# A change to a kernel

A Trainium2 kernel in Tile for eight cores. Each change is traced through the code before it is run; then its result is given, and at the end why.

## The inputs

From the reference program:

~~~python
kernel_name = 'mk_seq_preln_d1_jaxref_r8_6539bb'
~~~

The reference program's inputs, by name, type and shape, before any split over the cores:

~~~text
L0_attn_hidden_states: bfloat16 [8, 512, 128]
L0_attn_norm_w: bfloat16 [128]
L0_attn_in_proj_w: bfloat16 [128, 5152]
L0_attn_conv_w: bfloat16 [3072, 4]
L0_attn_conv_b: bfloat16 [3072]
L0_attn_dt_bias: bfloat16 [32]
L0_attn_A_log: bfloat16 [32]
L0_attn_D: bfloat16 [32]
L0_attn_gate_norm_w: bfloat16 [2048]
L0_attn_out_proj_w: bfloat16 [2048, 128]
L0_ffn_ln1_g: bfloat16 [128]
L0_ffn_ln1_b: bfloat16 [128]
L0_ffn_w1: bfloat16 [512, 128]
L0_ffn_b1: bfloat16 [512]
L0_ffn_ln2_g: bfloat16 [512]
L0_ffn_ln2_b: bfloat16 [512]
L0_ffn_w2: bfloat16 [128, 512]
L0_ffn_b2: bfloat16 [128]
~~~

## The kernel

This version passes the check below. Parts that the changes do not touch are left out, as marked.

~~~python
import numpy as np
import ml_dtypes
import concourse.bass as bass
import concourse.tile as tile
from concourse import mybir
F32 = mybir.dt.float32
BF16 = mybir.dt.bfloat16
ACT = mybir.ActivationFunctionType
OP = mybir.AluOpType
AX = mybir.AxisListType
EPS = 1e-5
NCH = 4
# ... lines 13 to 15 left out
CLAMP = -80.0
LNMIN = 2.0 ** -63
def input_shard_spec():
    return {"L0_attn_hidden_states": (("core_a", "core_b", "hbm"), None, None)}
def _consts():
# ... lines 21 to 28 left out
    for h in range(32):
        for q in range(3):
            rd[(h % 16) * 3 + q, h, :] = 1.0
    rd[48:112] = ((t[None, None, :] // 2) == np.arange(64)[:, None, None])
    ident = np.eye(128, dtype=np.float32)
    causal = (t[:, None] <= t[None, :]).astype(np.float32)
    misc = np.concatenate([ident, causal, np.ones((128, 128), np.float32)], axis=1)
    return ld.reshape(76, 1024).astype(bf), rd.reshape(112, 4096).astype(bf), misc.astype(bf)
def bcast(ap, axis, n):
    a = ap.unsqueeze(axis)
    s = list(a.shape)
    s[axis] = n
    return a.to_broadcast(s)
def kernel(tc, ins, outs):
    nc = tc.nc
    V, S, G, T, SY = nc.vector, nc.scalar, nc.gpsimd, nc.tensor, nc.sync
    out = outs[0]
    c_ld, c_rd, c_misc = _consts()
    d_ld = nc.inline_tensor(c_ld, name="c_ld")
    d_rd = nc.inline_tensor(c_rd, name="c_rd")
    d_misc = nc.inline_tensor(c_misc, name="c_misc")
    P = "L0_attn_"
    Fp = "L0_ffn_"
    x_d = ins[P + "hidden_states"]
    win = ins[P + "in_proj_w"]
    with tc.sbuf_pool(name="w", bufs=1) as wp, tc.sbuf_pool(name="k", bufs=2) as kp, \
# ... lines 55 to 61 stand in the diff
        def psD(shape, dt=F32, name="bankD"):
            return pD.tile(shape, dt, tag="bankD", name=name)
        def psM(shape, dt=F32, name="bankM"):
            return pM.tile(shape, dt, tag="bankM", name=name)
        mhalf = wp.tile([128, 8], F32, name="mhalf")
        V.memset(mhalf[:], -0.5)
        econ = wp.tile([128, 1], F32, name="econ")
        V.memset(econ[:], float(np.e))
        warm = wp.tile([128, 1], F32, name="warm")
        V.memset(warm[:], 1.0)
        def rsqrt(ap):
            G.tensor_tensor(out=ap, in0=ap, in1=mhalf[:, 0:ap.shape[1]], op=OP.pow)
        def table(func):
            S.activation(out=warm[:], in_=warm[:], func=func)
        def after(a, b):
            tc.add_manual_dep(a.ins, b.ins.name, mybir.DependencyInfo(mybir.DependencyClass.NoSync,
                              mybir.DependencyReason.DATA), reason="opens the bank")
        xb = wp.tile([128, NCH, 128], BF16, name="xb")
        SY.dma_start(out=xb[:], in_=x_d[0].rearrange("(c p) d -> p c d", p=128))
        t1 = ep.tile([24, 128, 4], BF16, name="t1")
        S.dma_start(out=t1[:], in_=ins[P + "conv_w"][:].rearrange("(j p) k -> j p k", p=128))
        misc = wp.tile([128, 3, 128], BF16, name="misc")
        SY.dma_start(out=misc[:], in_=d_misc[:].rearrange("p (a b) -> p a b", a=3))
        ident, causal, ones = misc[:, 0, :], misc[:, 1, :], misc[:, 2, :]
        table(ACT.Sqrt)
        nwc = wp.tile([128, 1], BF16, name="nwc")
        S.dma_start(out=nwc[:], in_=ins[P + "norm_w"][:].unsqueeze(1))
        Wbc = ep.tile([128, 1056], BF16, name="Wbc")
        SY.dma_start(out=Wbc[:], in_=win[:, 4096:5152])
        Wz = ep.tile([128, 2048], BF16, name="Wz")
        SY.dma_start(out=Wz[:], in_=win[:, 0:2048])
        pr2 = ep.tile([2, 4, 32], BF16, name="pr2")
        G.dma_start(out=pr2[0:1], in_=ins[P + "dt_bias"][:].partition_broadcast(4).unsqueeze(0))
        G.dma_start(out=pr2[1:2], in_=ins[P + "A_log"][:].partition_broadcast(4).unsqueeze(0))
        pr = ep.tile([64, 128], BF16, name="pr")
        V.memset(pr[:], 0.0)
        G.dma_start(out=pr[0:24, :], in_=ins[P + "conv_b"][:].rearrange("(j p) -> j p", p=128))
        dsm = ep.tile([64, 2], BF16, name="dsm")
        G.dma_start(out=dsm[32:48, :], in_=ins[P + "D"][:].rearrange("(a b) -> a b", b=2))
        G.dma_start(out=pr[48:64, :], in_=ins[P + "gate_norm_w"][:].rearrange("(j p) -> j p", p=128))
# ... lines 102 to 110 stand in the diff
            SY.dma_start(out=Wks[i][:].rearrange("p j k c -> p (j k c)"),
                         in_=cw_dr[i * 8:i * 8 + 8, :].rearrange("j x -> (j x)").partition_broadcast(128))
        def prep(j0, n):
# ... lines 114 to 128 stand in the diff
            V.bn_stats(out=st[:, c, :], in_=xb[:, c, :])
        for c in range(NCH):
            V.bn_aggr(out=mv[:, c, :], in_=st[:, c, :])
# ... lines 132 to 141 stand in the diff
                            op0=OP.subtract, op1=OP.mult)
        xnT = ep.tile([128, 516], BF16, name="xnT")
        V.memset(xnT[:, 0:3], 0.0)
        xtp = psA([128, NCH, 128], BF16, "xtp")
# ... lines 146 to 210 stand in the diff
        pf = wp.tile([128, 14], F32, name="pf")
        pfb = wp.tile([128, 14], BF16, name="pfb")
        b1c, l1g, l1b = pf[:, 0:4], pf[:, 12:13], pf[:, 13:14]
        def params():
            V.tensor_copy(out=pr[32:48, :].rearrange("a (b p) -> a b p", b=2), in_=bcast(dsm[32:48, :], 2, 64))
            prp = psM([128, 64], BF16, "prp")
            T.transpose(prp[:], pr[:], ident[0:64, 0:64])
            V.tensor_copy(out=pc[:], in_=prp[:])
            V.tensor_copy(out=pcb[:], in_=prp[:])
            G.tensor_tensor(out=diagD[:], in0=bcast(ident, 1, 16), in1=bcast(pcb[:, 32:48], 2, 128), op=OP.mult)
            G.tensor_tensor(out=wo[:], in0=wo[:], in1=bcast(pcb[:, 48:64], 2, 128), op=OP.mult)
        def ffn_params():
            prp = psM([128, 14], BF16, "prpf")
            T.transpose(prp[:], prf[:], ident[0:14, 0:14])
            V.tensor_copy(out=pf[:], in_=prp[:])
            V.tensor_copy(out=pfb[:], in_=prp[:])
        rsqrt(r1[:])
        diagD = wp.tile([128, 16, 128], BF16, name="diagD")
        base = wp.tile([128, NCH, 128], F32, name="base")
        for c in range(NCH):
            G.tensor_scalar(out=base[:, c, :], in0=xb[:, c, :], scalar1=mv[:, c, 0:1], scalar2=r1[:, c:c + 1],
                            op0=OP.subtract, op1=OP.mult)
        G.tensor_tensor(out=base[:], in0=base[:], in1=xb[:], op=OP.add)
# ... lines 234 to 245 stand in the diff
            S.activation(out=sz[:, j, :], in_=acc[:], func=ACT.Silu)
        Gms, E2s, decs, btoks, xtoks, xws, Hs = {}, {}, {}, {}, {}, {}, {}
        L3 = wp.tile([128, 8, 4, 128], BF16, name="L3")
        Ls = [Wks[2], Wks[0], Wks[1], L3]
        E23 = wp.tile([128, 2048], BF16, name="E23")
        E2t = {1: Wz, 2: E23, 3: Wx}
        wdec = wp.tile([128, 128], BF16, name="wdec")
        def toks(c):
            return slice(c * 128, (c + 1) * 128)
        def scores(c):
            tok = toks(c)
            Gm = wp.tile([128, 4, 2, 128], BF16, name=f"Gm{c}")
            gp = [psD([128, 4, 128], F32, "gp") for _ in range(2)]
            for g2 in range(4):
                for par in range(2):
                    r = slice(par * 64, par * 64 + 64)
                    T.matmul(gp[par][:, g2, :], lhsT=bct[r, g2, tok], rhs=bct[r, 4 + g2, tok], start=True, stop=True)
            for par in range(2):
                V.tensor_tensor(out=Gm[:, :, par, :], in0=gp[par][:], in1=bcast(causal, 1, 4), op=OP.mult)
            Gms[c] = Gm
            if c < NCH - 1:
                btok = wp.tile([128, 512], BF16, name=f"btok{c}")
                bp = psM([128, 4, 128], BF16, "bp")
                for g2 in range(4):
                    T.transpose(bp[:, g2, :], bct[:, g2, tok], ident)
                V.tensor_copy(out=btok[:], in_=bp[:].rearrange("p a b -> p (a b)"))
                btoks[c] = btok
        def xtok_(c, b):
            if b == 0:
                xtoks[c] = wp.tile([128, 2048], BF16, name=f"xtok{c}")
            tp = psM([128, 8, 128], BF16, "tpx")
            for j in range(8):
                T.transpose(tp[:, j, :], xT[:, b * 8 + j, toks(c)], ident)
            V.tensor_copy(out=xtoks[c][:, b * 1024:(b + 1) * 1024], in_=tp[:].rearrange("p a b -> p (a b)"))
        def ends():
            wps = psM([128, 128], F32, "wps")
            T.transpose(wps[:], wl[:], identf[:])
            V.tensor_copy(out=wdec[:], in_=wps[:])
        def load_e2(c):
            src = ec_dr[c * 32:c * 32 + 32, :].rearrange("(g r h) t -> r g (h t)", r=2, h=4)
            for par in range(2):
                SY.dma_start(out=E2t[c][par * 64:par * 64 + 64, :].rearrange("p (g x) -> p g x", g=4),
                             in_=src[par].partition_broadcast(64))
            E2s[c] = E2t[c][:].rearrange("p (g h t) -> p g h t", g=4, h=4)
        def ct(c):
            dec = wp.tile([128, 4, 4, 1], F32, name=f"dec{c}")
            G.tensor_copy(out=dec[:], in_=E2s[c][:, :, :, 127:128])
            decs[c] = dec
            G.tensor_tensor(out=E2s[c], in0=E2s[c], in1=bcast(bct[:, 4:8, toks(c)], 2, 4), op=OP.mult)
        def xw_(c, b):
            if b == 0:
                xws[c] = wp.tile([128, 32, 64], BF16, name=f"xw{c}")
# ... lines 298 to 309 stand in the diff
            Hn = wp.tile([128, 4, 4, 64], BF16, name=f"H{c}")
            if c > 0:
                Hd = wp.tile([128, 4, 4, 64], F32, name="Hd")
                G.tensor_tensor(out=Hd[:], in0=Hs[c - 1][:], in1=decs[c][:].to_broadcast([128, 4, 4, 64]), op=OP.mult)
            for b in range(2):
                sp = psM([128, 2, 4, 64], F32, "sp")
                for k in range(2):
                    for par in range(2):
                        g = 2 * (b * 2 + k) + par
                        T.matmul(sp[par * 64:par * 64 + 64, k].rearrange("p a b -> p (a b)"),
                                 lhsT=btoks[c][:, g * 64:(g + 1) * 64],
                                 rhs=xw[:, 4 * g:4 * g + 4, :].rearrange("p a b -> p (a b)"), start=True, stop=True)
                bs = slice(b * 2, b * 2 + 2)
                if c == 0:
                    S.copy(out=Hn[:, bs], in_=sp[:])
                else:
# ... lines 326 to 332 stand in the diff
            for i in range(2):
                for par in range(2):
                    g = 4 * q + 2 * i + par
                    for b in range(2):
                        j = 2 * g + b
                        mm = T.matmul(yps[par][:, i, b, :], lhsT=diagD[:, j, :], rhs=xT[:, j, tok],
                                      start=(i == 0 and b == 0), stop=False, skip_group_check=True)
                        if i == 0 and b == 0:
                            opener[par] = mm
                        else:
                            after(mm, opener[par])
            for i in range(2):
                for par in range(2):
                    g = 4 * q + 2 * i + par
                    for hh in range(4):
                        h = 4 * g + hh
                        o = slice((hh % 2) * 64, (hh % 2) * 64 + 64)
                        T.matmul(yps[par][o, i, hh // 2, :], lhsT=xtoks[c][:, h * 64:(h + 1) * 64], rhs=Ls[c][:, g, hh, :],
                                 start=False, stop=(c == 0), skip_group_check=True)
            if c > 0:
                for i in range(2):
                    for hh in range(4):
                        for par in range(2):
                            g2 = 2 * q + i
                            r = slice(par * 64, par * 64 + 64)
# ... lines 358 to 366 stand in the diff
                V.tensor_tensor(out=szv[:, q, :, par, :, tok], in0=src, in1=szv[:, q, :, par, :, tok], op=OP.mult)
        gsqs, rgs, x1s, hTs, ges, f1s = {}, {}, {}, {}, {}, {}
# ... lines 369 to 374 stand in the diff
                    T.matmul(ssp[:, g:g + 1], lhsT=gsq[:, 2 * g + b, :], rhs=ones[:, 0:1], start=(b == 0), stop=(b == 1))
            rg = kp.tile([128, 4], F32, tag=f"rg{hf}", name="rg")
# ... lines 377 to 406 stand in the diff
            hT = kp.tile([128, 128], BF16, tag="hT", name="hT")
            V.tensor_scalar(out=hT[:], in0=unp[:], scalar1=l1g, scalar2=l1b, op0=OP.mult, op1=OP.add)
# ... lines 409 to 437 stand in the diff
        G.memset(epsc[:], EPS)
        onesf = ep.tile([128, 128], F32, name="onesf")
# ... lines 440 to 445 stand in the diff
        scs = ep.tile([128, 2], F32, name="scs")
        terns = []
        w1T = wp.tile([128, 4, 128], BF16, name="w1T")
        w2T = ep.tile([128, 4, 128], BF16, name="w2T")
        w2c = wp.tile([128, 4, 132], BF16, name="w2c")
        w2g = ep.tile([128, 4, 128], BF16, name="w2g")
        bias2 = wp.tile([128, 128], F32, name="bias2")
        def ffn_scales():
            for i, src in enumerate((w1s[:].rearrange("p j d -> p (j d)"), w2s[:])):
                V.tensor_reduce(out=asum[:, i:i + 1], in_=src, axis=AX.X, op=OP.add, apply_absolute_value=True)
        def ffn_means():
            mp = psM([128, 2], F32, "mp")
# ... lines 458 to 463 stand in the diff
                neg = ep.tile([128, 512], BF16, name=f"neg{i}")
                V.tensor_scalar(out=pos[:], in0=src, scalar1=scs[:, i:i + 1], scalar2=0.5, op0=OP.mult, op1=OP.is_gt)
                V.tensor_scalar(out=neg[:], in0=src, scalar1=scs[:, i:i + 1], scalar2=-0.5, op0=OP.mult, op1=OP.is_lt)
                V.tensor_tensor(out=pos[:], in0=pos[:], in1=neg[:], op=OP.subtract)
                terns.append(pos)
        def ffn_transpose():
            for q_, dst in zip(terns, (w1T, w2T)):
                tp = psM([128, 4, 128], BF16, "tp")
                for j in range(4):
                    T.transpose(tp[:, j, :], q_[:, j * 128:(j + 1) * 128], ident)
                V.tensor_copy(out=dst[:], in_=tp[:])
            V.tensor_tensor(out=w2g[:], in0=w2T[:], in1=bcast(pfb[:, 4:8], 2, 128), op=OP.mult)
        def ffn_center():
            cs2 = psM([128, 128], F32, "cs2")
            for j in range(4):
                T.matmul(cs2[:], lhsT=ones, rhs=w2g[:, j, :], start=(j == 0), stop=(j == 3))
            V.scalar_tensor_tensor(out=w2c[:, :, 0:128], in0=bcast(cs2[:], 1, 4), scalar=-1.0 / 512.0, in1=w2g[:],
                                   op0=OP.mult, op1=OP.add)
            G.memset(w2c[:, :, 128:129], 1.0)
            bps = psM([1, 128], F32, "bps")
            for j in range(4):
                T.matmul(bps[:], lhsT=pfb[:, 8 + j:9 + j], rhs=w2T[:, j, :], start=(j == 0), stop=(j == 3))
            brow = ep.tile([1, 128], F32, name="brow")
            V.scalar_tensor_tensor(out=brow[:], in0=bps[:], scalar=m2[0:1, :], in1=b2row[:], op0=OP.mult, op1=OP.add)
            return brow
        def ffn_bias(brow):
# ... lines 490 to 608 stand in the diff
~~~

## The check

Each version is built for the chip and then run in the instruction-level simulator with its race detector on. The run must end, and the outputs must be finite and agree with the reference within bounds. A version can fail by a data race, a semaphore race, a deadlock, NaN or inf, wrong values, a read of memory that it has not written, or a refusal by the build. The simulator fills memory that was never written with NaN and refuses most reads of bytes that still belong to an earlier tile. Tile gives a tile its slot at its first write; tiles of one tag take their slots in the order in which the code first writes them, while other ready work may be reordered; a deadlock over slots is found when the kernel is built.

## Change 1, to the kernel above

~~~diff
--- before.py
+++ after.py
@@ -55,7 +55,7 @@
             tc.psum_pool(name="psA", bufs=4) as pA, tc.psum_pool(name="psD", bufs=2) as pD, \
             tc.psum_pool(name="psM", bufs=2) as pM, \
             tc.tile_pool(name="dr", bufs=1, space=bass.MemoryType.DRAM) as dp, \
-            tc.manual_schedule(engines={mybir.EngineType.Activation, mybir.EngineType.PE}):
+            tc.manual_schedule(engines={mybir.EngineType.Activation, mybir.EngineType.PE, mybir.EngineType.DVE}):
         ep = wp
         def psA(shape, dt=F32, name="bankA"):
             return pA.tile(shape, dt, tag="bankA", name=name)
@@ -102,9 +102,7 @@
         rst = ep.tile([128, 128], BF16, name="rst")
         V.memset(rst[:], 1.0)
         t1k = ep.tile([24, 4, 128], BF16, name="t1k")
-        V.tensor_copy(out=t1k[:], in_=t1[:].rearrange("j p k -> j k p"))
         cw_dr = dp.tile([24, 512], BF16, name="cw_dr")
-        SY.dma_start(out=cw_dr[:], in_=t1k[:].rearrange("j k p -> j (k p)"))
         Wks = [ep.tile([128, 8, 4, 128], BF16, name=f"Wk{i}") for i in range(3)]
         Wx = ep.tile([128, 2048], BF16, name="Wx")
         def load_cw(i):
@@ -114,15 +112,9 @@
             wsrc = Wbc[:, (j0 - 16) * 128:(j0 - 16 + n) * 128] if j0 >= 16 else Wx[:, j0 * 128:(j0 + n) * 128]
             wk = Wks[j0 // 8][:, j0 % 8:j0 % 8 + n]
             V.tensor_tensor(out=wk, in0=wk, in1=bcast(wsrc.rearrange("p (j c) -> p j c", j=n), 2, 4), op=OP.mult)
-        load_cw(2)
         SY.dma_start(out=Wx[:], in_=win[:, 2048:4096])
-        load_cw(0)
-        load_cw(1)
         RD = wp.tile([124, 4096], BF16, name="RD")
         LD = wp.tile([124, 2, 512], BF16, name="LD")
-        SY.dma_start(out=RD[0:48, :], in_=d_rd[0:48, :])
-        SY.dma_start(out=RD[60:124, :], in_=d_rd[48:112, :])
-        SY.dma_start(out=LD[48:124, :, :], in_=d_ld[:].rearrange("p (a b) -> p a b", a=2))
         st = wp.tile([128, NCH, 6], F32, name="st")
         mv = wp.tile([128, NCH, 2], F32, name="mv")
         for c in range(NCH):
@@ -132,10 +124,16 @@
         r2 = wp.tile([128, NCH], F32, name="r2")
         V.tensor_scalar(out=r2[:], in0=mv[:, :, 1], scalar1=1.0 + EPS, scalar2=EPS * EPS, op0=OP.mult, op1=OP.add)
         S.activation(out=r2[:], in_=r2[:], func=ACT.Sqrt)
-        table(ACT.Softplus)
+        table(ACT.Silu)
+        V.tensor_copy(out=t1k[:], in_=t1[:].rearrange("j p k -> j k p"))
         V.reciprocal(out=r2[:], in_=r2[:])
-        r1 = wp.tile([128, NCH], F32, name="r1")
-        V.tensor_scalar(out=r1[:], in0=mv[:, :, 1], scalar1=EPS, scalar2=None, op0=OP.add)
+        SY.dma_start(out=cw_dr[:], in_=t1k[:].rearrange("j k p -> j (k p)"))
+        load_cw(2)
+        load_cw(0)
+        load_cw(1)
+        SY.dma_start(out=RD[0:48, :], in_=d_rd[0:48, :])
+        SY.dma_start(out=RD[60:124, :], in_=d_rd[48:112, :])
+        SY.dma_start(out=LD[48:124, :, :], in_=d_ld[:].rearrange("p (a b) -> p a b", a=2))
         xn = ep.tile([128, NCH, 128], BF16, name="xn")
         for c in range(NCH):
             V.tensor_scalar(out=xn[:, c, :], in0=xb[:, c, :], scalar1=mv[:, c, 0:1], scalar2=r2[:, c:c + 1],
@@ -146,65 +144,72 @@
         for c in range(NCH):
             T.transpose(xtp[:, c, :], xn[:, c, :], ident)
         V.tensor_scalar(out=xnT[:, 3:515], in0=xtp[:].rearrange("p c t -> p (c t)"), scalar1=nwc[:], scalar2=None, op0=OP.mult)
-        dtp = psA([128, 128], F32, "dtp")
+        dtp = psM([128, 128], F32, "dtp")
         for c in range(NCH):
             T.matmul(dtp[c * 32:c * 32 + 32, :], lhsT=Wbc[:, 1024:1056], rhs=xnT[:, 3 + 128 * c:131 + 128 * c],
                      start=True, stop=True)
         pr2p = psM([128, 2], BF16, "pr2p")
         T.transpose(pr2p[:], pr2[:].rearrange("a c h -> a (c h)"), ident[0:2, 0:2])
+        r1 = wp.tile([128, NCH], F32, name="r1")
+        V.tensor_scalar(out=r1[:], in0=mv[:, :, 1], scalar1=EPS, scalar2=None, op0=OP.add)
         dtb = ep.tile([128, 1], F32, name="dtb")
         V.tensor_copy(out=dtb[:], in_=pr2p[:, 0:1])
         aneg = ep.tile([128, 1], F32, name="aneg")
         V.tensor_scalar(out=aneg[:], in0=pr2p[:, 1:2], scalar1=88.0, scalar2=-88.0, op0=OP.min, op1=OP.max)
         G.tensor_tensor(out=aneg[:], in0=econ[:], in1=aneg[:], op=OP.pow)
-        V.tensor_scalar(out=aneg[:], in0=aneg[:], scalar1=-1.0, scalar2=None, op0=OP.mult)
         dt = ep.tile([128, 128], F32, name="dt")
-        S.activation(out=dt[:], in_=dtp[:], func=ACT.Softplus, bias=dtb[:])
-        table(ACT.Ln)
         lnd = ep.tile([128, 128], F32, name="lnd")
-        V.tensor_scalar(out=lnd[:], in0=dt[:], scalar1=LNMIN, scalar2=None, op0=OP.max)
-        S.activation(out=lnd[:], in_=lnd[:], func=ACT.Ln)
-        table(ACT.Exp)
-        V.tensor_scalar(out=dt[:], in0=dt[:], scalar1=aneg[:], scalar2=CLAMP, op0=OP.mult, op1=OP.max)
         ca = ep.tile([128, 2, 128], F32, name="ca")
-        V.tensor_tensor_scan(out=ca[:, 0, :], data0=rst[:], data1=dt[:], initial=0.0, op0=OP.mult, op1=OP.add)
-        V.tensor_tensor(out=ca[:, 1, :], in0=lnd[:], in1=ca[:, 0, :], op=OP.subtract)
         wl = ep.tile([128, 128], F32, name="wl")
-        V.tensor_scalar(out=wl[:], in0=ca[:, 1, :], scalar1=ca[:, 0, 127:128], scalar2=None, op0=OP.add)
         ec = ep.tile([128, 128], BF16, name="ec")
-        S.activation(out=ec[:], in_=ca[:, 0, :], func=ACT.Exp)
-        S.activation(out=wl[:], in_=wl[:], func=ACT.Exp)
-        table(ACT.Silu)
         ec_dr = dp.tile([128, 128], BF16, name="ec_dr")
-        SY.dma_start(out=ec_dr[:], in_=ec[:])
         pcs = ep.tile([128, 3, 2, 128], BF16, name="pcs")
-        V.tensor_copy(out=pcs[:, 0], in_=ca[:])
-        V.tensor_tensor(out=ca[:], in0=ca[:], in1=pcs[:, 0], op=OP.subtract)
-        V.tensor_copy(out=pcs[:, 1], in_=ca[:])
-        V.tensor_tensor(out=pcs[:, 2], in0=ca[:], in1=pcs[:, 1], op=OP.subtract)
         c_dr = dp.tile([128, 3, 128], BF16, name="c_dr")
         a_dr = dp.tile([128, 3, 128], BF16, name="a_dr")
-        SY.dma_start(out=c_dr[:], in_=pcs[:, :, 0, :])
-        SY.dma_start(out=a_dr[:], in_=pcs[:, :, 1, :])
-        for c in range(NCH):
-            hs = slice(c * 32, c * 32 + 32)
-            SY.dma_start(out=RD[48 + 3 * c:51 + 3 * c, :].rearrange("q (h t) -> q h t", h=32),
-                         in_=c_dr[hs].rearrange("h q t -> q h t"))
-            SY.dma_start(out=LD[0:48, :, c * 128:c * 128 + 128], in_=a_dr[hs].rearrange("(f h) q t -> (h q) f t", f=2))
+        def dt_a():
+            table(ACT.Softplus)
+            S.activation(out=dt[:], in_=dtp[:], func=ACT.Softplus, bias=dtb[:])
+            table(ACT.Ln)
+            V.tensor_scalar(out=aneg[:], in0=aneg[:], scalar1=-1.0, scalar2=None, op0=OP.mult)
+            V.tensor_scalar(out=lnd[:], in0=dt[:], scalar1=LNMIN, scalar2=None, op0=OP.max)
+            V.tensor_scalar(out=dt[:], in0=dt[:], scalar1=aneg[:], scalar2=CLAMP, op0=OP.mult, op1=OP.max)
+            V.tensor_tensor_scan(out=ca[:, 0, :], data0=rst[:], data1=dt[:], initial=0.0, op0=OP.mult, op1=OP.add)
+            S.activation(out=lnd[:], in_=lnd[:], func=ACT.Ln)
+            table(ACT.Exp)
+        def dt_b():
+            V.tensor_tensor(out=ca[:, 1, :], in0=lnd[:], in1=ca[:, 0, :], op=OP.subtract)
+            V.tensor_scalar(out=wl[:], in0=ca[:, 1, :], scalar1=ca[:, 0, 127:128], scalar2=None, op0=OP.add)
+            S.activation(out=ec[:], in_=ca[:, 0, :], func=ACT.Exp)
+            S.activation(out=wl[:], in_=wl[:], func=ACT.Exp)
+            table(ACT.Silu)
+            SY.dma_start(out=ec_dr[:], in_=ec[:])
+            V.tensor_copy(out=pcs[:, 0], in_=ca[:])
+            V.tensor_tensor(out=ca[:], in0=ca[:], in1=pcs[:, 0], op=OP.subtract)
+            V.tensor_copy(out=pcs[:, 1], in_=ca[:])
+            V.tensor_tensor(out=pcs[:, 2], in0=ca[:], in1=pcs[:, 1], op=OP.subtract)
+            SY.dma_start(out=c_dr[:], in_=pcs[:, :, 0, :])
+            SY.dma_start(out=a_dr[:], in_=pcs[:, :, 1, :])
+            for c in range(NCH):
+                hs = slice(c * 32, c * 32 + 32)
+                SY.dma_start(out=RD[48 + 3 * c:51 + 3 * c, :].rearrange("q (h t) -> q h t", h=32),
+                             in_=c_dr[hs].rearrange("h q t -> q h t"))
+                SY.dma_start(out=LD[0:48, :, c * 128:c * 128 + 128], in_=a_dr[hs].rearrange("(f h) q t -> (h q) f t", f=2))
         w1s = ep.tile([128, 4, 128], BF16, name="w1s")
         SY.dma_start(out=w1s[:], in_=ins[Fp + "w1"][:].rearrange("(j p) d -> p j d", p=128))
         w2s = ep.tile([128, 512], BF16, name="w2s")
         SY.dma_start(out=w2s[:], in_=ins[Fp + "w2"][:])
+        wo = wp.tile([128, 16, 128], BF16, name="wo")
+        SY.dma_start(out=wo[:], in_=ins[P + "out_proj_w"][:].rearrange("(j p) d -> p j d", p=128))
         prf = ep.tile([14, 128], BF16, name="prf")
         SY.dma_start(out=prf[0:4, :], in_=ins[Fp + "b1"][:].rearrange("(j p) -> j p", p=128))
         SY.dma_start(out=prf[4:8, :], in_=ins[Fp + "ln2_g"][:].rearrange("(j p) -> j p", p=128))
         SY.dma_start(out=prf[8:12, :], in_=ins[Fp + "ln2_b"][:].rearrange("(j p) -> j p", p=128))
         SY.dma_start(out=prf[12:13, :], in_=ins[Fp + "ln1_g"][:].unsqueeze(0))
         SY.dma_start(out=prf[13:14, :], in_=ins[Fp + "ln1_b"][:].unsqueeze(0))
+        b1r = ep.tile([1, 512], BF16, name="b1r")
+        SY.dma_start(out=b1r[:], in_=ins[Fp + "b1"][:].unsqueeze(0))
         b2row = wp.tile([1, 128], BF16, name="b2row")
         SY.dma_start(out=b2row[:], in_=ins[Fp + "b2"][:].unsqueeze(0))
-        wo = wp.tile([128, 16, 128], BF16, name="wo")
-        SY.dma_start(out=wo[:], in_=ins[P + "out_proj_w"][:].rearrange("(j p) d -> p j d", p=128))
         pc = wp.tile([128, 64], F32, name="pc")
         pcb = wp.tile([128, 64], BF16, name="pcb")
         conv_b = pc[:, 0:24]
@@ -234,12 +239,16 @@
         xT = wp.tile([128, 16, 512], BF16, name="xT")
         bct = wp.tile([128, 8, 512], BF16, name="bct")
         sz = wp.tile([128, 16, 512], BF16, name="sz")
-        def conv_block(j):
-            acc = psA([128, 512], F32, "conv")
+        def conv_mm(j, pool=None):
+            acc = (pool or psA)([128, 512], F32, "conv")
             for k in range(4):
                 T.matmul(acc[:], lhsT=Wks[j // 8][:, j % 8, k, :], rhs=xnT[:, k:k + 512], start=(k == 0), stop=(k == 3))
+            return acc
+        def conv_act(j, acc):
             dst = xT[:, j, :] if j < 16 else bct[:, j - 16, :]
             S.activation(out=dst, in_=acc[:], func=ACT.Silu, bias=conv_b[:, j:j + 1])
+        def conv_block(j):
+            conv_act(j, conv_mm(j))
         def z_block(j):
             acc = psA([128, 512], F32, "zp")
             T.matmul(acc[:], lhsT=Wz[:, j * 128:(j + 1) * 128], rhs=xnT[:, 3:515], start=True, stop=True)
@@ -298,12 +307,13 @@
             h = slice(b * 16, b * 16 + 16)
             G.tensor_tensor(out=xws[c][:, h], in0=xtoks[c][:, b * 1024:(b + 1) * 1024].rearrange("p (h d) -> p h d", h=16),
                             in1=bcast(wdec[:, c * 32 + b * 16:c * 32 + b * 16 + 16], 2, 64), op=OP.mult)
-        def decay(c, k):
-            L = Ls[c]
+        def decay_exp(c, k):
             for g in range(2 * k, 2 * k + 2):
                 dps = psD([128, 512], F32, "dps")
                 T.matmul(dps[:], lhsT=LD[:, g // 4, toks(c)], rhs=RD[:, g * 512:(g + 1) * 512], start=True, stop=True)
-                S.activation(out=L[:, g].rearrange("p a b -> p (a b)"), in_=dps[:], func=ACT.Exp)
+                S.activation(out=Ls[c][:, g].rearrange("p a b -> p (a b)"), in_=dps[:], func=ACT.Exp)
+        def decay_mul(c, k):
+            L = Ls[c]
             V.tensor_tensor(out=L[:, 2 * k:2 * k + 2], in0=L[:, 2 * k:2 * k + 2], in1=bcast(Gms[c][:, k], 2, 4), op=OP.mult)
         def state(c):
             xw = xws[c]
@@ -326,7 +336,8 @@
                     V.tensor_tensor(out=Hn[:, bs], in0=Hd[:, bs], in1=sp[:], op=OP.add)
             Hs[c] = Hn
         szv = sz[:].rearrange("p (q i r b) t -> p q i r b t", q=2, i=2, r=2)
-        def out_half(c, q):
+        ypss = {}
+        def out_mm(c, q):
             tok = toks(c)
             yps = [psA([128, 2, 2, 128], F32, "yps") for _ in range(2)]
             opener = [None, None]
@@ -358,9 +369,12 @@
                             o = slice((hh % 2) * 64, (hh % 2) * 64 + 64)
                             T.matmul(yps[par][o, i, hh // 2, :], lhsT=Hs[c - 1][r, g2, hh, :], rhs=E2s[c][r, g2, hh, :],
                                      start=False, stop=True, skip_group_check=True)
+            ypss[c, q] = yps
+        def out_mul(c, q):
+            tok = toks(c)
             for par in range(2):
-                src = yps[par][:]
-                if c == 2:
+                src = ypss[c, q][par][:]
+                if c == 2 or (c == 3 and par == 1):
                     yb = kp.tile([128, 2, 2, 128], BF16, tag="yb", name="yb")
                     S.copy(out=yb[:], in_=src)
                     src = yb[:]
@@ -369,6 +383,9 @@
         def square(c, hf):
             gsq = Ls[c][:, 4 * hf:4 * hf + 2].rearrange("p a b t -> p (a b) t")
             S.activation(out=gsq, in_=sz[:, 8 * hf:8 * hf + 8, toks(c)], func=ACT.Square)
+            gsqs[c, hf] = gsq
+        def sums(c, hf):
+            gsq = gsqs[c, hf]
             ssp = psM([128, 4], F32, "ssp")
             for g in range(4):
                 for b in range(2):
@@ -377,30 +394,37 @@
             V.tensor_scalar(out=rg[:], in0=ssp[:], scalar1=1.0 / 256.0, scalar2=EPS, op0=OP.mult, op1=OP.add)
             rsqrt(rg[:])
             rgs[c, hf] = rg
-        def project(c, hf):
-            if hf == 0:
-                x1s[c] = kp.tile([128, 128], F32, tag="x1", name="x1")
-            x1 = x1s[c]
-            op_ = psA([128, 4, 128], F32, "op")
+        ops = {}
+        def proj_mm(c, hf):
+            op_ = psD([128, 4, 128], F32, "op")
             for k in range(4):
                 for b in range(2):
                     j = 8 * hf + 2 * k + b
                     T.matmul(op_[:, k, :], lhsT=sz[:, j, toks(c)], rhs=wo[:, j, :], start=(b == 0), stop=(b == 1))
+            ops[c, hf] = op_
+        def proj_acc(c, hf):
+            if hf == 0:
+                x1s[c] = kp.tile([128, 128], F32, tag="x1", name="x1")
+            x1 = x1s[c]
             for k in range(4):
                 prev = base[:, c, :] if (hf, k) == (0, 0) else x1[:]
-                V.scalar_tensor_tensor(out=x1[:], in0=op_[:, k, :], scalar=rgs[c, hf][:, k:k + 1], in1=prev, op0=OP.mult, op1=OP.add)
-            if hf == 1:
-                s6 = kp.tile([128, 6], F32, tag="s6", name="s6")
-                m2v = kp.tile([128, 2], F32, tag="m2v", name="m2v")
-                V.bn_stats(out=s6[:], in_=x1[:])
-                V.bn_aggr(out=m2v[:], in_=s6[:])
-                rr = kp.tile([128, 1], F32, tag="rr", name="rr")
-                V.tensor_scalar(out=rr[:], in0=m2v[:, 1:2], scalar1=1.0 + EPS, scalar2=EPS * EPS, op0=OP.mult, op1=OP.add)
-                rsqrt(rr[:])
-                un = kp.tile([128, 128], BF16, tag="un", name="un")
-                V.tensor_scalar(out=un[:], in0=x1[:], scalar1=m2v[:, 0:1], scalar2=rr[:], op0=OP.subtract, op1=OP.mult)
-                G.tensor_tensor(out=x1[:], in0=x1[:], in1=bias2[:], op=OP.add)
-                f1s[c] = un
+                V.scalar_tensor_tensor(out=x1[:], in0=ops[c, hf][:, k, :], scalar=rgs[c, hf][:, k:k + 1], in1=prev, op0=OP.mult, op1=OP.add)
+        def norm(c):
+            x1 = x1s[c]
+            s6 = kp.tile([128, 6], F32, tag="s6", name="s6")
+            m2v = kp.tile([128, 2], F32, tag="m2v", name="m2v")
+            V.bn_stats(out=s6[:], in_=x1[:])
+            V.bn_aggr(out=m2v[:], in_=s6[:])
+            rr = kp.tile([128, 1], F32, tag="rr", name="rr")
+            V.tensor_scalar(out=rr[:], in0=m2v[:, 1:2], scalar1=1.0 + EPS, scalar2=EPS * EPS, op0=OP.mult, op1=OP.add)
+            rsqrt(rr[:])
+            f1s[c] = m2v, rr
+        def norm2(c):
+            m2v, rr = f1s[c]
+            un = kp.tile([128, 128], BF16, tag="un", name="un")
+            V.tensor_scalar(out=un[:], in0=x1s[c][:], scalar1=m2v[:, 0:1], scalar2=rr[:], op0=OP.subtract, op1=OP.mult)
+            G.tensor_tensor(out=x1s[c][:], in0=x1s[c][:], in1=bias2[:], op=OP.add)
+            f1s[c] = un
         def ffn_a(c):
             unp = psM([128, 128], BF16, "unp")
             T.transpose(unp[:], f1s[c][:], ident)
@@ -409,29 +433,41 @@
             hTs[c] = hT
         def ffn_b(c):
             f1 = psD([128, 4, 128], F32, "f1")
+            first = None
             for j in range(4):
-                T.matmul(f1[:, j, :], lhsT=w1T[:, j, :], rhs=hTs[c][:], start=True, stop=True)
+                mm = T.matmul(f1[:, j, :], lhsT=b1t[:, j * 128:(j + 1) * 128], rhs=ones, start=(j == 0), stop=False,
+                              skip_group_check=True)
+                if j == 0:
+                    first = mm
+                else:
+                    after(mm, first)
+            for j in range(4):
+                T.matmul(f1[:, j, :], lhsT=w1T[:, j, :], rhs=hTs[c][:], start=False, stop=True, skip_group_check=True)
             ge = kp.tile([128, 4, 128], BF16, tag="ge", name="ge")
-            for j in range(4):
-                S.activation(out=ge[:, j, :], in_=f1[:, j, :], func=ACT.Gelu, bias=b1c[:, j:j + 1], scale=m1)
+            S.activation(out=ge[:], in_=f1[:], func=ACT.Gelu, scale=m1)
+            ges[c] = ge
+        def ffn_sq(c):
+            ge = ges[c]
             ge2 = kp.tile([128, 4, 128], BF16, tag="ge2", name="ge2")
             E = V if c == NCH - 1 else G
-            for hf in range(2):
-                E.tensor_tensor(out=ge2[:, 2 * hf:2 * hf + 2], in0=ge[:, 2 * hf:2 * hf + 2], in1=ge[:, 2 * hf:2 * hf + 2], op=OP.mult)
-            ges[c] = ge, ge2
-        def ffn_c(c, mine):
-            ge, ge2 = ges[c]
+            E.tensor_tensor(out=ge2[:], in0=ge[:], in1=ge[:], op=OP.mult)
             f2 = psD([128, 160], F32, "f2")
             for j in range(4):
                 T.matmul(f2[:, 0:129], lhsT=ge[:, j, :], rhs=w2c[:, j, 0:129], start=(j == 0), stop=(j == 3))
+            ges[c] = ge2, f2
+        def ffn_c(c, mine):
+            ge2, f2 = ges[c]
+            mean = kp.tile([128, 4], F32, tag="mean", name="mean")
+            V.tensor_scalar(out=mean[:, 0:1], in0=f2[:, 128:129], scalar1=1.0 / 512.0, scalar2=None, op0=OP.mult)
+            V.scalar_tensor_tensor(out=mean[:, 1:2], in0=mean[:, 0:1], scalar=mean[:, 0:1], in1=epsc[:], op0=OP.mult, op1=OP.subtract)
             f2s = psM([128, 2], F32, "f2s")
             for j in range(4):
                 T.matmul(f2s[:, 0:1], lhsT=ge2[:, j, :], rhs=ones[:, 0:1], start=(j == 0), stop=(j == 3))
-            mean = kp.tile([128, 4], F32, tag="mean", name="mean")
-            V.tensor_scalar(out=mean[:, 0:1], in0=f2[:, 128:129], scalar1=1.0 / 512.0, scalar2=None, op0=OP.mult)
-            V.scalar_tensor_tensor(out=mean[:, 1:2], in0=mean[:, 0:1], scalar=mean[:, 0:1], in1=epsc[:], op0=OP.mult, op1=OP.subtract)
             V.scalar_tensor_tensor(out=mean[:, 2:3], in0=f2s[:, 0:1], scalar=1.0 / 512.0, in1=mean[:, 1:2], op0=OP.mult, op1=OP.subtract)
             rsqrt(mean[:, 2:3])
+            ges[c] = mean, f2
+        def ffn_d(c, mine):
+            mean, f2 = ges[c]
             V.tensor_scalar(out=mean[:, 3:4], in0=mean[:, 2:3], scalar1=m2, scalar2=None, op0=OP.mult)
             V.scalar_tensor_tensor(out=mine, in0=f2[:, 0:128], scalar=mean[:, 3:4], in1=x1s[c][:], op0=OP.mult, op1=OP.add)
         epsc = wp.tile([128, 1], F32, name="epsc")
@@ -440,6 +476,8 @@
         G.memset(onesf[:], 1.0)
         identf = ep.tile([128, 128], F32, name="identf")
         G.tensor_copy(out=identf[:], in_=ident)
+        b1t = wp.tile([128, 512], BF16, name="b1t")
+        G.memset(b1t[:], 0.0)
         asum = ep.tile([128, 2], F32, name="asum")
         mns = wp.tile([128, 2], F32, name="mns")
         m1, m2 = mns[:, 0:1], mns[:, 1:2]
@@ -458,6 +496,10 @@
             T.matmul(mp[:], lhsT=onesf[:], rhs=asum[:], start=True, stop=True)
             V.tensor_scalar(out=mns[:], in0=mp[:], scalar1=1.0 / 65536.0, scalar2=1e-5, op0=OP.mult, op1=OP.max)
             V.reciprocal(out=scs[:], in_=mns[:])
+            b1f = ep.tile([1, 512], F32, name="b1f")
+            V.tensor_scalar(out=b1f[:], in0=b1r[:], scalar1=scs[0:1, 0:1], scalar2=None, op0=OP.mult)
+            V.tensor_copy(out=b1t[0:1, :], in_=b1f[:])
+            V.tensor_tensor(out=b1t[32:33, :], in0=b1f[:], in1=b1t[0:1, :], op=OP.subtract)
         def ffn_tern():
             for i, src in enumerate((w1s[:].rearrange("p j d -> p (j d)"), w2s[:])):
                 pos = ep.tile([128, 512], BF16, name=f"pos{i}")
@@ -490,119 +532,190 @@
             bb = psM([128, 128], F32, "bb")
             T.matmul(bb[:], lhsT=onesf[0:1, :], rhs=brow[:], start=True, stop=True)
             V.tensor_copy(out=bias2[:], in_=bb[:])
-        for j in range(4):
-            z_block(j)
-        ends()
-        for j in range(4, 8):
+        for j in range(16):
             z_block(j)
         params()
+        dt_a()
         prep(16, 4)
         prep(20, 4)
-        for i in range(8):
-            z_block(8 + i)
-            conv_block(16 + i)
+        accs = {}
+        for i in range(6):
+            accs[16 + i] = conv_mm(16 + i, psA if i < 4 else psD)
+        dt_b()
+        for i in range(6):
+            conv_act(16 + i, accs[16 + i])
+        prep(0, 4)
+        conv_block(22)
+        conv_block(23)
+        ends()
+        prep(4, 4)
         for c in range(1, 3):
             load_e2(c)
-        prep(0, 4)
-        prep(4, 4)
-        conv_block(0)
-        conv_block(1)
-        scores(0)
-        conv_block(2)
-        scores(1)
-        ct(1)
+        ffn_params()
+        for j in range(3):
+            conv_block(j)
+        ffn_scales()
         prep(8, 4)
         conv_block(3)
-        ffn_scales()
+        scores(0)
+        ct(1)
+        conv_block(4)
+        scores(1)
+        ffn_means()
+        conv_block(5)
         scores(2)
-        conv_block(4)
+        prep(12, 4)
+        conv_block(6)
         scores(3)
-        ffn_params()
-        prep(12, 4)
-        conv_block(5)
-        ffn_means()
-        conv_block(6)
+        load_e2(3)
         ffn_tern()
         conv_block(7)
-        load_e2(3)
-        for k in range(4):
-            decay(0, k)
-            conv_block(8 + k)
+        accs[8] = conv_mm(8)
+        decay_exp(0, 0)
+        accs[9] = conv_mm(9)
+        decay_exp(0, 1)
+        xtok_(0, 0)
+        decay_exp(0, 2)
+        decay_mul(0, 0)
+        xtok_(1, 0)
+        decay_exp(0, 3)
+        decay_mul(0, 1)
+        xtok_(2, 0)
+        decay_mul(0, 2)
+        decay_exp(1, 0)
+        xtok_(3, 0)
+        decay_mul(0, 3)
+        decay_exp(1, 1)
+        for c in range(3):
+            xw_(c, 0)
+        ct(2)
+        out_mm(0, 0)
+        decay_exp(1, 2)
+        decay_mul(1, 0)
+        decay_mul(1, 1)
+        decay_exp(1, 3)
+        out_mul(0, 0)
+        ct(3)
         ffn_transpose()
-        for k in range(4):
-            xtok_(k, 0)
-            decay(1, k)
-            if k < 3:
-                xw_(k, 0)
+        decay_mul(1, 2)
+        decay_mul(1, 3)
+        conv_act(8, accs[8])
+        conv_act(9, accs[9])
+        conv_block(10)
+        conv_block(11)
         brow = ffn_center()
-        ct(2)
         for j in range(12, 16):
             conv_block(j)
-        ct(3)
+        square(0, 0)
         ffn_bias(brow)
         mines = [wp.tile([128, 128], BF16, name=f"mine{c}") for c in range(NCH)]
         every = [wp.tile([128, 8, 128], BF16, name=f"every{c}") for c in range(NCH)]
-        out_half(0, 0)
+        decay_exp(2, 0)
         xtok_(0, 1)
         xw_(0, 1)
-        decay(2, 0)
+        decay_exp(2, 1)
         xtok_(1, 1)
         xw_(1, 1)
-        decay(2, 1)
+        decay_mul(2, 0)
+        out_mm(0, 1)
         xtok_(2, 1)
         xw_(2, 1)
-        decay(2, 2)
+        decay_exp(2, 2)
+        decay_mul(2, 1)
+        out_mul(0, 1)
         xtok_(3, 1)
-        out_half(0, 1)
-        decay(2, 3)
+        decay_exp(2, 3)
         state(0)
-        decay(3, 0)
-        square(0, 0)
-        out_half(1, 0)
-        decay(3, 1)
+        decay_mul(2, 2)
+        decay_exp(3, 0)
+        decay_mul(2, 3)
+        out_mm(1, 0)
+        decay_exp(3, 1)
+        out_mul(1, 0)
+        sums(0, 0)
+        decay_mul(3, 0)
         square(0, 1)
-        project(0, 0)
-        out_half(1, 1)
-        decay(3, 2)
-        project(0, 1)
         state(1)
-        decay(3, 3)
+        decay_exp(3, 2)
+        out_mm(1, 1)
+        decay_mul(3, 1)
+        decay_exp(3, 3)
+        out_mul(1, 1)
+        square(1, 0)
+        sums(0, 1)
+        decay_mul(3, 2)
+        state(2)
+        square(1, 1)
         table(ACT.Gelu)
         with tc.collective(replica_groups=[list(range(8))], shared_outs=[e[:] for e in every], sems=NCH) as cc:
             def send(c):
                 inc = cc.remote_dma_broadcast_einops(every[c][:], mines[c][:], remote_sem=cc.sems[c], repeat="R p f -> S p R f")
                 cc.wait_inc(cc.sems[c], inc, acquire=[every[c][:]])
                 SY.dma_start(out=out[:, c * 128:(c + 1) * 128, :].rearrange("r p d -> p r d"), in_=every[c][:])
-            square(1, 0)
-            out_half(2, 0)
+            proj_mm(0, 0)
+            proj_acc(0, 0)
+            decay_mul(3, 3)
+            out_mm(2, 0)
+            proj_mm(0, 1)
+            out_mul(2, 0)
+            proj_acc(0, 1)
+            sums(1, 0)
+            norm(0)
+            out_mm(2, 1)
+            proj_mm(1, 0)
+            square(2, 0)
+            norm2(0)
+            out_mul(2, 1)
+            sums(1, 1)
             ffn_a(0)
-            square(1, 1)
-            project(1, 0)
+            proj_acc(1, 0)
+            out_mm(3, 0)
+            square(2, 1)
+            proj_mm(1, 1)
+            sums(2, 0)
+            out_mul(3, 0)
+            proj_acc(1, 1)
             ffn_b(0)
-            out_half(2, 1)
-            project(1, 1)
-            state(2)
+            norm(1)
+            out_mm(3, 1)
+            square(3, 0)
+            norm2(1)
+            ffn_sq(0)
+            sums(2, 1)
+            out_mul(3, 1)
+            ffn_a(1)
             ffn_c(0, mines[0][:])
+            proj_mm(2, 0)
+            square(3, 1)
+            sums(3, 0)
+            proj_acc(2, 0)
+            ffn_d(0, mines[0][:])
             send(0)
-            square(2, 0)
-            out_half(3, 0)
-            ffn_a(1)
-            square(2, 1)
-            project(2, 0)
+            proj_mm(2, 1)
+            sums(3, 1)
+            proj_acc(2, 1)
             ffn_b(1)
-            out_half(3, 1)
-            project(2, 1)
+            norm(2)
+            proj_mm(3, 0)
+            ffn_sq(1)
+            proj_acc(3, 0)
+            norm2(2)
             ffn_c(1, mines[1][:])
+            proj_mm(3, 1)
+            proj_acc(3, 1)
+            norm(3)
+            ffn_a(2)
+            ffn_d(1, mines[1][:])
             send(1)
-            square(3, 0)
-            project(3, 0)
-            ffn_a(2)
-            square(3, 1)
             ffn_b(2)
-            project(3, 1)
+            norm2(3)
+            ffn_a(3)
+            ffn_sq(2)
+            ffn_b(3)
             ffn_c(2, mines[2][:])
+            ffn_sq(3)
+            ffn_d(2, mines[2][:])
             send(2)
-            ffn_a(3)
-            ffn_b(3)
             ffn_c(3, mines[3][:])
+            ffn_d(3, mines[3][:])
             send(3)
~~~

### Trace

1. Hunks in order.
 - `manual_schedule` gains `EngineType.DVE`.
 - The `t1k` copy, the `cw_dr` write, the `load_cw` calls and the `RD`/`LD` constant loads move below the `r2` square root.
 - `dtp` moves from psA to psM, and `r1` moves down.
 - The dt chain becomes `dt_a`/`dt_b`; `b1r` is new and the `wo` load moves up.
 - `conv_block` splits into `conv_mm`/`conv_act` with an optional pool, `decay` into `decay_exp`/`decay_mul`, and `out_half` into `out_mm`/`out_mul`.
 - `sums` leaves `square`.
 - `project` becomes `proj_mm` (psD instead of psA), `proj_acc`, `norm` and `norm2`.
 - `ffn_b` gets a bias matmul from `b1t`; `ffn_sq` and `ffn_d` are split off.
 - `b1t`/`b1f` are built in `ffn_means`.
 - The driver sequence is rewritten.

2. Moved setup. `load_cw(i)` reads `cw_dr`, and the `cw_dr` write stands above `load_cw(2)`; it reads `t1k`, copied above it. `r1` is written before `rsqrt(r1[:])`, which stands later in the code. `wl` is filled inside `dt_b`, and `ends()` is called after it. `load_e2(1)` reads `ec_dr` after `dt_b` wrote it, and overwrites `Wz` after all sixteen `z_block` calls. `load_e2(3)` overwrites `Wx` after `prep(12, 4)`, the last reader. Each read has its writer earlier in the code.

3. psM, bufs=2. Does `dtp` starve it? `dtp` is live until the Softplus in `dt_a`. `pr2p` is released by the two DVE reads into `dtb` and `aneg`, both above the driver. `params()` then allocates `prp`, so `dtp` plus `prp` makes two. Even if `prp` had to wait on `dtp`'s slot, the Softplus stands on ACT behind the sixteen z Silus only and needs `dtb`, already earlier on DVE. It can proceed, so no cycle arises here.

4. psA, bufs=4, and psD, bufs=2. `accs[16..19]` take four psA banks and `accs[20..21]` two psD banks, all drained by `conv_act` before `conv_block(22)`. Later `accs[8]` and `accs[9]` stay live across `out_mm(0, 0)`, which takes two `yps`: 2 + 2 = 4. `out_mul(0, 0)` and the two `conv_act` calls come before `conv_block(10)`. The count fits exactly.

5. Reused weight tiles. `Ls[0]` is `Wks[2]`, last read by `conv_block(23)` before `decay_exp(0, 0)`. `Ls[1]` is `Wks[0]`, last read by `conv_block(7)` before `decay_exp(1, 0)`. `Ls[2]` is `Wks[1]`, last read by `conv_block(15)` before `decay_exp(2, 0)`. `square(0, 0)` writes `Ls[0][:, 0:2]` after `out_mm(0, 0)` read them, while `out_mm(0, 1)` reads groups 4 to 7. Contents are right in code order.

6. The bias matmul. `b1t` is zeroed by `G.memset`, then row 0 gets the bf16 of b1/m1 and row 32 the remainder. Both inputs of the subtract start at partition 0, so they share a quadrant, and the output starts at 32. `rhs=ones` sums both rows. In `f1`, `start=(j == 0)` clears the whole bank once; columns j=1..3 then find clear bits and overwrite, and the `w1T` matmuls add. The Trainium skill states exactly this for `first_mm`: bits are cleared over the bank, and later flagless writes overwrite where clear and add where set. `scale=m1` restores b1. Values are sound.

7. kp tags, bufs=2, in the send section. For `rg0`: `sums(2, 0)` needs `rgs[0, 0]` released, and `proj_acc(0, 0)` is earlier; `sums(3, 0)` needs `proj_acc(1, 0)`, also earlier. For `rg1`: `sums(2, 1)` follows `proj_acc(0, 1)`, and `sums(3, 1)` follows `proj_acc(1, 1)`. These fit.

8. Tag `x1`, also in kp with bufs=2: `x1s[c] = kp.tile([128, 128], F32, tag="x1", name="x1")`. Its first write is the k=0 `V.scalar_tensor_tensor(out=x1[:], ...)` in `proj_acc(c, 0)`. Its last read is `in1=x1s[c][:]` in `ffn_d(c)`, also on V. Is the tile of chunk 0 released before chunk 2 needs a slot?
 - `proj_acc(0, 0)`: x1 of chunk 0 takes one slot; live 1.
 - `proj_acc(1, 0)`: x1 of chunk 1 takes the other; live 2.
 - The driver then reads `ffn_c(0, mines[0][:])`, `proj_mm(2, 0)`, `square(3, 1)`, `sums(3, 0)`, `proj_acc(2, 0)`, `ffn_d(0, mines[0][:])`.
 - At `proj_acc(2, 0)` chunk 0 still awaits `ffn_d(0)`. Chunk 1 still awaits its own `ffn_d(1)`, which is later yet. Both slots are held.
 So the third x1 needs a slot that only `ffn_d(0)` can release, and that read comes after it in code.

9. Can `ffn_d(0)` overtake? `ffn_d(0)` needs `mean`, `f2` and `x1s[0]`, all made earlier, so a free scheduler could place it first. But hunk 1 lists DVE in `manual_schedule`, so DVE instructions keep the code's order. The first V instruction of `proj_acc(2, 0)` therefore waits for the release of x1 of chunk 0. The release waits for the V instruction of `ffn_d(0)`, which stands behind it on the same queue. That is a closed cycle. Before the change, `ffn_c(0, ...)` held the last x1 read and stood before `project(2, 0)`.

10. The same pattern recurs: `proj_acc(3, 0)` stands before `ffn_d(1, mines[1][:])`, so x1 of chunk 3 would wait on chunk 1 in the same way.

11. Remaining tiles. psD around that point: `f2` of chunk 0 plus `op` of (2, 0) makes two, and `proj_acc(2, 0)` would release `op`, so psD alone does not block. `mean` has two slots and chunk 2's `ffn_c` follows `ffn_d(0)`, so that tag fits. The `send` calls each follow the `ffn_d` that fills their `mines[c]`. The whole SBUF total is not formed here; growth is a few KiB per partition (`b1t`, `b1r`, `b1f`).

12. Weighing. Values, bank flags and weight-tile reuse hold in code order. The fault is the `x1` tag: two slots, three live tiles, and first write and release on one engine now held to program order. It does not depend on timing. The forecast is a slot deadlock, found while the kernel is built.

Verdict before the run: it deadlocks (chance of passing: 4 in 100).

### Result

The version deadlocked.

~~~text
concourse.bass_interp.DeadlockException: Deadlock detected!
Tile op_1453 (needed by I-1454, InstMatmult from kernel.py::403) is waiting for a slot of tag 'bankD' of pool 'psD' (bufs=2); all of that tag's slots are held by f2_1386, op_1421.
Tile x1_1443 (needed by I-1444, InstTensorScalarPtr from kernel.py::411) is waiting for a slot of tag 'x1' (without tag= or offset=, a tile's tag is its name) of pool 'k' (bufs=2); all of that tag's slots are held by x1_1080, x1_1243.
If the tiles on a line above must be live at the same time, raise bufs= for their tag or give some of them another tag.
Core 0, ins I-1445, InstTensorScalarPtr from kernel.py::411 deadlocked waiting for instruction I-1444, InstTensorScalarPtr from kernel.py::411 to complete in instruction I-1445
Core 0, ins I-1446, InstTensorScalarPtr from kernel.py::411 deadlocked waiting for instruction I-1445, InstTensorScalarPtr from kernel.py::411 to complete in instruction I-1446
Core 0, ins I-1448, InstTensorScalarPtr from kernel.py::471 deadlocked waiting for instruction I-1447, InstTensorScalarPtr from kernel.py::411 to start in instruction I-1448
Core 0, ins I-1449, InstTensorScalarPtr from kernel.py::472 deadlocked waiting for instruction I-1448, InstTensorScalarPtr from kernel.py::471 to complete in instruction I-1449
Core 0, ins I-1450, InstRemoteDMABroadcastHostgenTriggerAnt from kernel.py::652 deadlocked waiting for instruction I-1449, InstTensorScalarPtr from kernel.py::472 to complete in instruction I-1450
~~~

## Trying a fix

Steps 8 to 10 found this fault. x1_1443 is the tile of chunk 2, x1_1080 and x1_1243 those of chunks 0 and 1; I-1449 is the final V instruction of `ffn_d(0)`. The bankD line follows: op_1421 awaits `proj_acc(2, 0)`, f2_1386 awaits `ffn_d(0)`. Three slots are needed; tags by chunk parity supply four.

~~~diff
--- before.py
+++ after.py
@@ -405,5 +405,5 @@
         def proj_acc(c, hf):
             if hf == 0:
-                x1s[c] = kp.tile([128, 128], F32, tag="x1", name="x1")
+                x1s[c] = kp.tile([128, 128], F32, tag=f"x1{c % 2}", name="x1")
             x1 = x1s[c]
             for k in range(4):
~~~

Each parity tag has two slots and serves two chunks, so no x1 waits for a release. `proj_acc(2, 0)` then frees its bankD tile, and `proj_mm(2, 1)` gets a slot while `f2` keeps the other. The later psD order and the tags `un`, `mean`, `ge`, `ge2` and `hT` count out at two or fewer. The cost is 1 KiB more SBUF per partition, whose total is not printed. Wrong values or a race hidden by the deadlock remain possible. Chance of passing: 86 in 100.

The patched version passed the check.

The pass confirms that four `x1` slots remove the deadlock, that the bankD wait went with it, and that the added SBUF fits; the patched version was not run on a chip. The patch cures the fault for the check and gives up only 1 KiB per partition; no overlap or part of the change goes. Moving the `ffn_d` calls, and `ffn_c(1, ...)` with `ffn_d(1)`, ahead of the later `proj_acc(c, 0)` calls is another place to mend, not run.

## Why change 1 failed

The deciding rule comes from the message and the code: a slot is held until its tile's last access, and a manually scheduled engine keeps code order. Before the change, DVE was not in `manual_schedule`, and `ffn_c(0, ...)` held chunk 0's last `x1` read and stood before `project(2, 0)`.

On a chip. The build stops while the instructions are being ordered, so no program exists and nothing reaches a chip.

The trace in hindsight. The forecast was right, by the true cause: step 8's slot count and step 9's in-order DVE.
Step 3, "behind the sixteen z Silus only": ACT also runs the `r2` `Sqrt` and `table` calls before that Softplus; its conclusion stands.
Step 8, "only `ffn_d(0)` can release": `ffn_d(1)` would free chunk 1's slot as well, but it stands later still, as the step's own previous line says.
Step 11's psD count agrees with the message, and the patched version passed with psD left at two slots.
Step 10's second `x1` cycle was not run alone; the patched version lacks it, since chunks 1 and 3 have two slots of their own.
Step 11 left the SBUF total open; the patched version, with two more `x1` slots, was built and passed, so it fits.

To carry over. Where an engine is listed in `manual_schedule`, count at each first write of a tag the tiles already written whose last access stands later in the code. If they fill `bufs`, and every access that could free a slot must itself wait for that write, behind it on the same engine or through another one, the kernel deadlocks. Count again when an engine is added to the list or a last access moves later.
